# Conditioned RMS-normalised gated GELU feed-forward layer with quantised down projection

A Trainium2 kernel in raw Bass, and a series of changes to it. Each change is traced through the code, then its result is given.

The kernel runs five engine queues over eight batches: batch 0 also prepares the up weights and sums the magnitudes of the down weights, batch 1 also clips, rounds and transposes the down weights, batches 2 to 6 run in a loop, and batch 7 is written out separately. Each up-weight tile is transposed by the tensor engine in four chunks, each into one of three PSUM banks (`WB`), and split into a high and a low fp16 part in `wslots`. The first four tiles stay resident, while the other twelve pass through four ring slots and are stored to and reloaded from `scratch`. Seven block products per tile, each made of three fp16 matmul terms per contraction step, build the up projection; the scalar engine takes snapshots and applies GELU, and the vector engine forms, quantises and rescales the hidden values. Counting semaphores order every hand-over between engines, and DMA completions add 16 to theirs.

## The inputs

The reference program's inputs, by name, type and shape:

~~~text
x: float32 [8, 512, 512]
cond_256: float32 [8, 128]
L0_cond_norm_w: float32 [512, 128]
L0_cond_up_w: float32 [4096, 512]
L0_cond_down_w: float32 [512, 2048]
~~~

## The kernel

This version passes the check below. Parts that the changes do not touch are left out, as marked.

~~~python
import concourse.bass as bass
from concourse import mybir
from contextlib import ExitStack
def gated_ffn_program(nc, x, cond, norm_w, up_w, down_w, out):
    F32, F16, I32 = mybir.dt.float32, mybir.dt.float16, mybir.dt.int32
    ALU, ACT, AX = mybir.AluOpType, mybir.ActivationFunctionType, mybir.AxisListType
    P = nc.NUM_PARTITIONS
    B, T, D = x.shape
    C = cond.shape[1]
    FF = down_w.shape[1]
    KT = D // P
    TT = T // P
    FT = FF // P
    VG = 2
    VC = 3
    LAST = B - 1
    BEFORE = LAST - 1
    H = T // 2
    KP = KT // 2
    MAGIC = 1.5 * 2.0 ** 23
    EXPONENT = 0x7F800000
    TINY = 2.0 ** -100
    W_GAIN = 2.0 ** 10
    H_GAIN = 2.0 ** 6
    RMS_EPS = 1e-6
    QMAX, QMIN, QEPS = 127.0, -128.0, 1e-5
    NA, NB = 7, 7
# ... lines 28 to 31 left out
    W_CHUNKS = [(0, 2), (2, 2), (4, 2), (6, 1)]
    NC = len(W_CHUNKS)
    CHUNK_OF = {A11: 0, S1: 0, S2: 1, S4: 1, A12: 2, S3: 2, A22: 3}
    MIX = 6
    X_CUTS = [(0, 3), (3, 4)]
    K_ORDER = [0, 2, 1, 3]
    KEPT = 4
    RING = 4
    LOADS = (FT - KEPT) // RING
    EARLY = 2
    PAIRS = FT // 2
    PAIR_ORDER = [(EARLY // 2 + i) % PAIRS for i in range(PAIRS)]
    QUANT_FROM = 2
    MAX_GROUPS = [(0, 2), (2, 4), (6, 3), (9, 3), (12, 3), (15, 1)]
    MAX_OPS = 2 * len(MAX_GROUPS) - 1
    MAX_AFTER = {s + n - 1: j for j, (s, n) in enumerate(MAX_GROUPS)}
    DOWN_AFTER = {10: 0, 12: 1, 13: 2, 14: 3}
    STAGED_AT = {0: 0, 1: 1, 3: 2, 5: 3}
    BY_TILE_FROM = 6
    WSTAGE = 3
    SQUARES_AT = {2: (0, 1), 3: (2, 3)}
    RMS_AT, REFINE_AT, NORMALISE_AT = 4, 5, 5
    XT_AT = {6: 0, 7: 1, 8: 2, 11: 3}
    XF_AT = {6: 0, 7: 1, 10: 2, 11: 3}
    XMIX_AT = {8: 0, 12: 1}
    XHI_AT = {8: 0, 9: 1, 12: 2, 13: 3}
    XLO_AT = {9: 0, 10: 1, 13: 2, 14: 3}
    PIECES = 2 * KT
    PC = FF // 2
    DW_SUM = {2 * i: i for i in range(PIECES)}
    DW_CLIP = {1 + i: i for i in range(PIECES)}
    DW_TERN = {2 + i: i for i in range(PIECES)}
# ... lines 64 to 67 left out
    SLOT = 2 * NA * KP * P
    scratch = nc.dram_tensor("w_scratch", (FT - KEPT, P, SLOT), F16, kind="Internal").ap()
    ctx = ExitStack()
    with ctx:
        def sb(name, shape, dt):
            return ctx.enter_context(nc.sbuf_tensor(name, shape, dt))
        def pb(name):
            return ctx.enter_context(nc.psum_tensor(name, [P, 512], F32))
        def sem(name):
            return ctx.enter_context(nc.semaphore(name))
        def at_least(engine, signal, n):
            if not isinstance(n, int) or n > 0:
                engine.wait_ge(signal, n)
# ... lines 81 to 125 left out
        def is_first(b):
            return isinstance(b, int) and b == 0
        def is_final(b):
            return isinstance(b, int) and b == LAST
        def h_tiles(b, s, n):
            at = s * T + (b % 2 * FT * T if s < EARLY else 0)
            return h[:, bass.ds(at, n * T)].rearrange("p (n t) -> p n t", t=T)
        def h_tile(b, s):
            return h_tiles(b, s, 1).rearrange("p n t -> p (n t)")
        def dq_of(b):
            return dq_end if is_final(b) else dq
        def q_of(b, i):
            s = 2 * PAIR_ORDER[i]
            to = q_end if is_final(b) else q[:, :]
            return to[:, s * T:(s + 2) * T].rearrange("p (n t) -> p n t", t=T)
        def slot_of(s):
            return s if s < KEPT else KEPT + (s - KEPT) % RING
        def w_part(s, part, blk, n):
            return wslots[:, slot_of(s), (part * NA + blk) * KP * P:(part * NA + blk + n) * KP * P]
        def w_tile(s, part, blk, kp):
            at = ((part * NA + blk) * KP + kp) * P
            return wslots[:, slot_of(s), at:at + P]
        def wf(s):
            return q32[:, s % 2 * NA * KP * P:(s % 2 + 1) * NA * KP * P].rearrange("p (a n) -> p a n", a=NA)
        def x_part(b, part, kp, blk, n):
            at = b % 2 * (2 * KP * NB * H) + ((part * KP + kp) * NB + blk) * H
            return xT[:, bass.ds(at, n * H)]
        def xf_of(b, kp):
            return xf2 if is_first(b) and kp else xf1[:, :]
        def c_of(b, s, v):
            v = min(v, 1) if is_first(b) else v
            return c_all[:, bass.ds(b * (FT * VC) + (s * VC + v), 1)]
        def scl_of(b, k):
            return scl[:, bass.ds(b + k * B, 1)]
        def x_block(ap, b):
            return ap[b] if isinstance(b, int) else ap[bass.ds(b, 1)].rearrange("o p t d -> p (o t) d")
        def x_tile(ap, b, t):
            return ap[b, :, t, :] if isinstance(b, int) else ap[bass.ds(b, 1), :, t, :].rearrange("o p d -> p (o d)")
        def dw_out(i):
            k, a = divmod(i, 2)
            return dT[:, a * PAIRS:(a + 1) * PAIRS, k * P:(k + 1) * P], \
                Y[i % 2][:, :].bitcast(F16).rearrange("p (f d) -> p f d", d=P)
        BA = [pb("A0"), pb("A1")]
        BB = [pb("B0"), pb("B1")]
        X = pb("X")
        S = pb("S")
        Y = [pb("Y0"), pb("Y1")]
        WB = [S, Y[0], Y[1]]
        LASTY = [BA[0], BA[1], BB[0], BB[1]]
        X0 = [X, BA[1], BB[1], BB[0]]
        consts_ready = sem("consts_ready")
        ident_steps = sem("ident_steps")
        cond_loaded = sem("cond_loaded")
# ... lines 179 to 193 left out
        xn_ready = sem("xn_ready")
        xT_psum = sem("xT_psum")
        xf_ready = sem("xf_ready")
        xmix_steps = sem("xmix_steps")
        xhi_ready = sem("xhi_ready")
        xlo_ready = sem("xlo_ready")
        w_loaded = [sem(f"w_loaded{i}") for i in range(WSTAGE)]
        w_steps = sem("w_steps")
        w_scale_ready = sem("w_scale_ready")
        mix_steps = sem("mix_steps")
        wT_psum = sem("wT_psum")
        whi_ready = sem("whi_ready")
        wlo_psum = sem("wlo_psum")
        wlo0_ready = sem("wlo0_ready")
        wlo_ready = sem("wlo_ready")
        w_stored = [sem(f"w_stored{i}") for i in range(RING)]
        w_in = [sem(f"w_in{i}") for i in range(RING)]
        c_ready = sem("c_ready")
        dw_loaded = [sem(f"dw_loaded{i}") for i in range(2)]
        dw_sums = sem("dw_sums")
        dw_total_psum = sem("dw_total_psum")
        dw_steps = sem("dw_steps")
        dw_scale_ready = sem("dw_scale_ready")
        dw_added = sem("dw_added")
        dw_clipped = sem("dw_clipped")
        dw_rounded = sem("dw_rounded")
        dT_psum = sem("dT_psum")
        dT_ready = sem("dT_ready")
        p1_psum = sem("p1_psum")
        p5_psum = sem("p5_psum")
        u2_psum = sem("u2_psum")
# ... lines 225 to 249 left out
        y_psum = sem("y_psum")
        y_done = sem("y_done")
        xres_loaded = [sem(f"xres_loaded{i}") for i in range(2)]
        ystage_free = [sem(f"ystage_free{i}") for i in range(2)]
        tail_stored = sem("tail_stored")
        block = ctx.enter_context(nc.Block())
        @block.sync
        def _(sp):
            def load_w(p):
                if p >= WSTAGE:
                    sp.wait_ge(mix_steps, MIX * (p - WSTAGE) + 2)
                sp.dma_start(wst[:, p % WSTAGE], up_v[p]).then_inc(w_loaded[p % WSTAGE], 16)
            def store_slot(s):
                sp.wait_ge(wlo0_ready, s + 1)
                sp.wait_ge(wlo_ready, (NC - 1) * (s + 1))
                sp.dma_start(scratch[s - KEPT], wslots[:, slot_of(s), :]).then_inc(w_stored[(s - KEPT) % RING], 16)
            def load_slot(b, s):
                sp.wait_ge(gate_psum, FT * b + (s - RING + 1 if s >= KEPT + RING else s - RING + 1 - KEPT))
                sp.dma_start(wslots[:, slot_of(s), :], scratch[s - KEPT]).then_inc(w_in[(s - KEPT) % RING], 16)
            def load_dw(i, n):
                k, a = divmod(i, 2)
                if n >= 2 and n < PIECES + 2:
                    sp.wait_ge(dw_sums, n - 1)
                elif n >= PIECES + 2:
                    sp.wait_ge(dw_rounded, n - PIECES - 1)
                sp.dma_start(dwb[:, i % 2, :], dw_v[k, a]).then_inc(dw_loaded[i % 2], 16)
            def load_x(b):
                sp.dma_start(xin[:, :, :], x_block(x_v, b)).then_inc(x_loaded, 16)
            def load_xres(b, t):
                sp.dma_start(xres[:, t % 2, :], x_tile(x_v, b, t)).then_inc(xres_loaded[t % 2], 16)
            def store_y(b, t):
                sp.wait_ge(y_done, TT * b + (t + 1))
                sp.dma_start(x_tile(out_v, b, t), ystage[:, t % 2, :]).then_inc(ystage_free[t % 2], 16)
            def batch(b, first=False, final=False):
                load_slot(b, 7)
                if not final:
                    sp.wait_ge(xT_psum, KT * b + KT)
                    load_x(b + 1)
                if first:
# ... lines 289 to 315 left out
                store_y(b - 1, 3)
            sp.dma_start(nw, norm_w.rearrange("(k p) c -> p k c", p=P)).then_inc(norm_w_loaded, 16)
            load_w(0)
            for t in range(TT):
                sp.dma_start(xin[:, t, :], x_tile(x_v, 0, t)).then_inc(x0_loaded[t], 16)
            for p in range(1, WSTAGE):
                load_w(p)
            sp.wait_ge(xT_psum, KT)
            load_x(1)
            load_dw(0, 0)
            load_dw(1, 1)
            for s in range(FT):
                if s + WSTAGE < FT:
                    load_w(s + WSTAGE)
                if s % 2 and s // 2 + 2 < PIECES:
                    load_dw(s // 2 + 2, s // 2 + 2)
                if s >= KEPT:
                    store_slot(s)
            for i in range(RING):
                sp.wait_ge(w_stored[i], 16 * LOADS)
            for s in range(4, 7):
                load_slot(1, s)
            load_dw(0, PIECES)
            load_dw(1, PIECES + 1)
            batch(1, first=True)
            with sp.Fori(2, LAST) as b:
                batch(b)
            batch(LAST, final=True)
            sp.wait_ge(xT_psum, KT * B)
            load_x(LAST)
            for t in range(TT):
                store_y(BEFORE, t)
                if t + 2 < TT:
                    load_xres(BEFORE, t + 2)
            for t in range(TT):
                sp.wait_ge(y_done, TT * LAST + t + 1)
                sp.dma_start(out_v[LAST, :, t, :], ytail[:, t, :]).then_inc(tail_stored, 16)
            for i in range(2):
                sp.wait_ge(ystage_free[i], 16 + 16 * LAST * TT // 2)
            sp.wait_ge(tail_stored, 16 * TT)
        @block.gpsimd
        def _(pool):
            pool.memset(ident[:, :], 0.0).then_inc(ident_steps, 1)
            pool.memset(ones[:, :], 1.0)
            pool.memset(neg_half[:, :], -0.5)
            pool.wait_ge(ident_steps, 1)
            pool.affine_select(out=ident[:, :], in_=ident[:, :], compare_op=ALU.not_equal, fill=1.0,
                               base=0, pattern=[[-1, P]], channel_multiplier=1).then_inc(ident_steps, 1)
            pool.wait_ge(ident_steps, 2)
            pool.tensor_scalar(minus16[:, :], ident[:, :], -1.0, 1.0, ALU.mult, ALU.mult).then_inc(consts_ready, 1)
            pool.tensor_copy(ident16[:, :], ident[:, :]).then_inc(consts_ready, 1)
            def rsqrt(b):
                pool.wait_ge(ms_ready, b + 1)
                pool.tensor_tensor(r_pow[:, :], ms[:, :], neg_half[:, :], ALU.pow).then_inc(pow_ready, 1)
            def w_mix(p):
                f = wf(p)
                done = MIX * p
                pool.wait_ge(w_scale_ready, p + 1)
                if p >= 2:
                    pool.wait_ge(wT_psum, NC * (p - 1))
                pool.tensor_scalar(f[:, A21:A22 + 1, :].rearrange("p a n -> p (a n)"), wst[:, p % WSTAGE, 1, :],
                                   inv_w[:, VG * p + 1:VG * p + 2], 1.0, ALU.mult, ALU.mult).then_inc(mix_steps, 1)
# ... lines 378 to 388 left out
            def gate_second(b, s):
                n = FT * b + (s + 1)
                pool.wait_ge(u3_snap, n)
                pool.wait_ge(p5_snap, n)
                pool.tensor_tensor(snapC[:, s % 2, 0:H], snapC[:, s % 2, 0:H], snapC[:, s % 2, H:T], ALU.add)\
                    .then_inc(gate2_ready, 1)
# ... lines 395 to 412 left out
            def batch(b, first=False, final=False):
                for s in range(FT):
                    gate_second(b if s else b - 1, (s - 1) % FT)
                    if not final:
                        if s == RMS_AT:
                            rsqrt(b + 1)
                        if s in XMIX_AT:
                            x_mix(b + 1, XMIX_AT[s])
                    if first and s in DW_CLIP:
                        down_clip(DW_CLIP[s])
            w_mix(0)
            rsqrt(0)
            w_mix(1)
            for s in range(FT):
# ... lines 427 to 432 left out
                if s in XMIX_AT:
                    x_mix(1, XMIX_AT[s])
            batch(1, first=True)
            with pool.Fori(2, LAST) as b:
                batch(b)
            batch(LAST, final=True)
            gate_second(LAST, FT - 1)
        @block.scalar
        def _(act):
# ... lines 442 to 454 left out
            def x_out(b, j, bank=X):
                k = K_ORDER[j]
                act.wait_ge(xT_psum, KT * b + (j + 1))
                if not is_first(b):
                    act.wait_ge(xlo_ready, 4 * b + (2 if j >= 2 else 0))
                act.activation(xf_of(b, k % KP)[:, k // KP * T:(k // KP + 1) * T], bank[:, :], ACT.Copy,
                               scale=scl_of(b, k)).then_inc(xf_ready, 1)
            def x_high(b, kp, cut):
                blk, n = X_CUTS[cut]
                act.wait_ge(xmix_steps, 8 * b + (4 * kp + (4 if cut else 2)))
                act.activation(x_part(b, 0, kp, blk, n), xf_of(b, kp)[:, blk * H:(blk + n) * H], ACT.Copy)\
                    .then_inc(xhi_ready, 1)
            def w_high(p, c):
                blk, n = W_CHUNKS[c]
                at = NC * p + c
                act.wait_ge(wT_psum, at + 1)
                if p >= KEPT + RING and c == 0:
                    act.wait_ge(w_stored[(p - KEPT) % RING], 16 * ((p - KEPT) // RING))
                    act.wait_ge(gate_psum, p - RING + 1)
                act.activation(w_part(p, 0, blk, n), WB[at % 3][:, 0:n * KP * P], ACT.Copy).then_inc(whi_ready, 1)
            def w_low_first(p):
                blk, n = W_CHUNKS[0]
                act.wait_ge(wlo_psum, p + 1)
                act.activation(w_part(p, 1, blk, n), WB[NC * p % 3][:, 0:n * KP * P], ACT.Copy).then_inc(wlo0_ready, 1)
            def snap_u3(b, s):
                act.wait_ge(u3_psum, FT * b + (s + 1))
                act.activation(snapC[:, s % 2, 0:H], BA[s % 2][:, 0:H], ACT.Copy).then_inc(u3_snap, 1)
            def snap_p1(b, s):
                act.wait_ge(p1_psum, FT * b + (s + 1))
                at_least(act, val_ready, FT * b + (s - 1))
                act.activation(snapPU[:, s % 2, 0:H], BA[s % 2][:, 0:H], ACT.Copy).then_inc(p1_snap, 1)
            def snap_p5(b, s):
                act.wait_ge(p5_psum, FT * b + (s + 1))
                act.activation(snapC[:, s % 2, H:T], BB[s % 2][:, H:T], ACT.Copy).then_inc(p5_snap, 1)
            def snap_u2(b, s):
                act.wait_ge(u2_psum, FT * b + (s + 1))
                act.activation(snapPU[:, s % 2, H:T], BA[s % 2][:, 0:H], ACT.Copy).then_inc(u2_snap, 1)
            def gelu_first(b, s):
                act.wait_ge(gate_psum, FT * b + (s + 1))
                at_least(act, h_ready, FT * b + (s - 1))
                act.activation(g[:, s % 2, 0:H], BA[s % 2][:, 0:H], ACT.Gelu, scale=c_of(b, s, 1))\
                    .then_inc(gelu1_done, 1)
            def gelu_second(b, s):
                act.wait_ge(gate2_ready, FT * b + (s + 1))
                act.activation(g[:, s % 2, H:T], snapC[:, s % 2, 0:H], ACT.Gelu, scale=c_of(b, s, 2))\
                    .then_inc(gelu2_done, 1)
            def add_magic(i):
                pair = h_tiles(LAST, 2 * PAIR_ORDER[i], 2)
                act.wait_ge(qe_clipped, i + 1)
                act.activation(pair, pair, ACT.Copy, bias=MAGIC).then_inc(qe_magic, 1)
            def q_round(i):
                act.wait_ge(qe_magic, (i + 1) // 2)
                act.activation(q_of(LAST, i), h_tiles(LAST, 2 * PAIR_ORDER[i], 2), ACT.Copy, bias=-MAGIC)\
                    .then_inc(qe_ready_act, 1)
            def x_ahead(b, s):
                if s in SQUARES_AT:
                    squares(b, SQUARES_AT[s])
                if s in XF_AT:
                    x_out(b, XF_AT[s])
                if s in XHI_AT:
                    x_high(b, *divmod(XHI_AT[s], 2))
            def batch(b, first=False, final=False):
                for s in range(FT):
# ... lines 518 to 524 left out
                    if not final:
                        x_ahead(b + 1, s)
                    if first and s in DW_TERN:
                        i = DW_TERN[s]
                        act.wait_ge(dT_psum, i + 1)
                        act.activation(*dw_out(i), ACT.Copy).then_inc(dT_ready, 1)
            squares(0)
            for c in range(3):
                w_high(0, c)
            w_low_first(0)
            act.wait_ge(scl_ready, 1)
            for j in range(KT):
                x_out(0, j, X0[j])
            for cut in range(2):
                for kp in range(KP):
                    x_high(0, kp, cut)
            w_high(0, 3)
            for s in range(FT):
                if s > 0:
                    snap_u3(0, s - 1)
                snap_p1(0, s)
                snap_p5(0, s)
                if s + 1 < FT:
                    w_high(s + 1, 0)
                if s > 0:
                    act.wait_ge(c_ready, s)
                    gelu_first(0, s - 1)
                snap_u2(0, s)
                if s + 1 < FT:
                    w_low_first(s + 1)
                    w_high(s + 1, 1)
                if s > 0:
                    gelu_second(0, s - 1)
                if s + 1 < FT:
                    w_high(s + 1, 2)
                x_ahead(1, s)
                if s in DW_SUM:
                    i = DW_SUM[s]
                    act.wait_ge(dw_loaded[i % 2], 16 * (i // 2 + 1))
                    act.activation(dwb[:, i % 2, :], dwb[:, i % 2, :], ACT.Abs, accum_out=dwsum[:, i:i + 1])\
                        .then_inc(dw_sums, 1)
                if s + 1 < FT:
                    w_high(s + 1, 3)
            act.wait_ge(c_ready, FT + VC)
            batch(1, first=True)
            with act.Fori(2, LAST) as b:
                batch(b)
            batch(LAST, final=True)
            snap_u3(LAST, FT - 1)
            gelu_first(LAST, FT - 1)
# ... lines 575 to 579 left out
        def _(dve):
            def rms(b):
                dve.wait_ge(squares_ready, b + 1)
                dve.tensor_scalar(ms[:, :], ss[:, :], 1.0 / D, RMS_EPS, ALU.mult, ALU.add).then_inc(ms_ready, 1)
            def refine(b):
                dve.wait_ge(pow_ready, b + 1)
                dve.tensor_tensor(r_a[:, :], r_pow[:, :], r_pow[:, :], ALU.mult).then_inc(newton_steps, 1)
                dve.wait_ge(newton_steps, 3 * b + 1)
                dve.tensor_tensor(r_b[:, :], r_a[:, :], ms[:, :], ALU.mult).then_inc(newton_steps, 1)
                dve.wait_ge(newton_steps, 3 * b + 2)
                dve.tensor_scalar(r_a[:, :], r_b[:, :], -0.5, 1.5, ALU.mult, ALU.add).then_inc(newton_steps, 1)
                dve.wait_ge(newton_steps, 3 * b + 3)
                dve.tensor_tensor(rstd[:, :], r_pow[:, :], r_a[:, :], ALU.mult).then_inc(rstd_ready, 1)
            def normalise(b):
                dve.wait_ge(rstd_ready, b + 1)
                for t in range(TT):
                    dve.tensor_scalar(xin[:, t, :], xin[:, t, :], rstd[:, t:t + 1], None, ALU.mult).then_inc(xn_ready, 1)
# ... lines 597 to 605 left out
            def x_low(b, kp, cut, nth):
                blk, n = X_CUTS[cut]
                dve.wait_ge(xhi_ready, 4 * b + nth)
                dve.tensor_tensor(x_part(b, 1, kp, blk, n), xf_of(b, kp)[:, blk * H:(blk + n) * H],
                                  x_part(b, 0, kp, blk, n), ALU.subtract).then_inc(xlo_ready, 1)
            def w_scale(p):
                pair = slice(VG * p, VG * p + VG)
                dve.wait_ge(w_loaded[p % WSTAGE], 16 * (p // WSTAGE + 1))
                dve.tensor_reduce(inv_w[:, pair], wst[:, p % WSTAGE, :, :], AX.X, ALU.max,
                                  apply_absolute_value=True).then_inc(w_steps, 1)
                dve.wait_ge(w_steps, 3 * p + 1)
                dve.tensor_scalar(c_w[:, pair], inv_w[:, pair], TINY, 1.0 / W_GAIN, ALU.max, ALU.mult)\
                   .then_inc(w_steps, 1)
                dve.wait_ge(w_steps, 3 * p + 2)
                dve.tensor_scalar(c_w[:, pair].bitcast(I32), c_w[:, pair].bitcast(I32), EXPONENT, None,
                                  ALU.bitwise_and).then_inc(w_steps, 1)
                dve.wait_ge(w_steps, 3 * p + 3)
                dve.reciprocal(inv_w[:, pair], c_w[:, pair]).then_inc(w_scale_ready, 1)
            def w_low(p, c):
                blk, n = W_CHUNKS[c]
                at = NC * p + c
                dve.wait_ge(whi_ready, at + 1)
                dve.tensor_tensor(w_part(p, 1, blk, n), WB[at % 3][:, 0:n * KP * P], w_part(p, 0, blk, n), ALU.subtract)\
                    .then_inc(wlo_ready, 1)
            def c_first(p):
                pair = slice(VG * p, VG * p + VG)
                dve.tensor_scalar(c_all[:, VC * p:VC * p + VG], c_w[:, pair], c_b[:, 0:1], None, ALU.mult)\
                   .then_inc(c_ready, 1)
            def value(b, s):
                n = FT * b + (s + 1)
                dve.wait_ge(val_psum, n)
                dve.wait_ge(u2_snap, n)
                dve.tensor_tensor(h_tile(b, s), BB[s % 2][:, :], snapPU[:, s % 2, :], ALU.add).then_inc(val_ready, 1)
            def hidden(b, s):
                n = FT * b + (s + 1)
                dve.wait_ge(gelu2_done, n)
                dve.wait_ge(val_ready, n)
                dve.scalar_tensor_tensor(out=h_tile(b, s), in0=h_tile(b, s), scalar=c_of(b, s, 0), in1=g[:, s % 2, :],
                                         op0=ALU.mult, op1=ALU.mult).then_inc(h_ready, 1)
            def largest(b, s):
# ... lines 646 to 654 left out
                dve.tensor_reduce(into[:, :], h_tiles(b, first, n).rearrange("p n t -> p t n"), AX.X, ALU.max,
                                  apply_absolute_value=True).then_inc(max_ready, 1)
                if j > 0:
                    dve.wait_ge(max_ready, MAX_OPS * b + 2 * j)
# ... lines 659 to 670 left out
            def q_scale(b, i):
                pair = h_tiles(b, 2 * PAIR_ORDER[i], 2)
                dve.wait_ge(qscale_psum, b + 1)
                dve.tensor_tensor(pair, pair, S[:, :].unsqueeze(1).to_broadcast([P, 2, T]), ALU.mult)\
                   .then_inc(q_scaled, 1)
            def q_round(b, i):
                dve.wait_ge(q_scaled, PAIRS * b + (i + 1))
                dve.tensor_scalar(q_of(b, i), h_tiles(b, 2 * PAIR_ORDER[i], 2), MAGIC, MAGIC, ALU.add, ALU.subtract)\
                   .then_inc(q_rounded, 1)
            def q_clip(b, i):
                dve.wait_ge(q_rounded, PAIRS * b + (i + 1))
                dve.tensor_scalar(q_of(b, i), q_of(b, i), QMAX, QMIN, ALU.min, ALU.max).then_inc(q_ready, 1)
            def qe_clip(i):
                pair = h_tiles(LAST, 2 * PAIR_ORDER[i], 2)
                dve.wait_ge(q_scaled, PAIRS * LAST + (i + 1))
                dve.tensor_scalar(pair, pair, QMAX, QMIN, ALU.min, ALU.max).then_inc(qe_clipped, 1)
            def qe_round(i):
                dve.wait_ge(qe_clipped, i + 1)
                dve.tensor_scalar(q_of(LAST, i), h_tiles(LAST, 2 * PAIR_ORDER[i], 2), MAGIC, MAGIC, ALU.add, ALU.subtract)\
                   .then_inc(qe_ready, 1)
            def y_out(b, t, bank, res, stage):
                dve.wait_ge(dq_ready, b + 1)
                dve.wait_ge(y_psum, TT * b + (t + 1))
                dve.scalar_tensor_tensor(out=stage, in0=bank[:, :], scalar=dq_of(b)[:, t:t + 1], in1=res,
                                         op0=ALU.mult, op1=ALU.add).then_inc(y_done, 1)
            def staged_out(b, t):
                use = 32 * b + 16 * (t // 2 + 1)
                dve.wait_ge(xres_loaded[t % 2], use)
                dve.wait_ge(ystage_free[t % 2], use)
                y_out(b, t, Y[t % 2], xres[:, t % 2, :], ystage[:, t % 2, :])
# ... lines 701 to 709 left out
            def down_round(i):
                dve.wait_ge(dw_clipped, i + 1)
                at_least(dve, dT_psum, i - 1)
                dve.tensor_scalar(tern[:, i % 2, :], dwb[:, i % 2, :], MAGIC, None, ALU.subtract).then_inc(dw_rounded, 1)
            def batch(b, first=False, final=False):
                for s in range(FT):
                    if first and s == 0:
                        down_mean()
                    if s == 1:
# ... lines 719 to 721 left out
                    if not final:
# ... lines 723 to 727 left out
                        if s in XLO_AT:
                            x_low(b + 1, *divmod(XLO_AT[s], 2), XLO_AT[s] + 1)
                    if first and s in DW_TERN:
                        down_round(DW_TERN[s])
                    if 0 <= s - QUANT_FROM < PAIRS:
                        q_scale(b - 1, s - QUANT_FROM)
                        q_round(b - 1, s - QUANT_FROM)
                        q_clip(b - 1, s - QUANT_FROM)
                    if not final and s - 1 in DOWN_AFTER:
                        staged_out(b - 1, DOWN_AFTER[s - 1])
                    of, before = (b, s - 1) if s else (b - 1, FT - 1)
# ... lines 739 to 750 left out
            dve.tensor_reduce(bmax[:, :], scl[:, :].rearrange("p (k b) -> p b k", b=B), AX.X, ALU.max,
                              apply_absolute_value=True).then_inc(scl_steps, 1)
            dve.wait_ge(bmaxT_psum, 1)
            dve.tensor_reduce(brow[:, :], BA[1][0:B, 0:P], AX.X, ALU.max).then_inc(scl_steps, 1)
            rms(0)
            dve.wait_ge(bmax_psum, 1)
            dve.tensor_scalar(c_b[:, :], BA[0][:, 0:B], TINY, 1.0 / H_GAIN, ALU.max, ALU.mult).then_inc(scl_steps, 1)
            dve.wait_ge(scl_steps, 4)
            dve.tensor_scalar(c_b[:, :].bitcast(I32), c_b[:, :].bitcast(I32), EXPONENT, None, ALU.bitwise_and)\
               .then_inc(scl_steps, 1)
            dve.wait_ge(scl_steps, 5)
            dve.reciprocal(inv_b[:, :], c_b[:, :]).then_inc(scl_steps, 1)
            dve.wait_ge(scl_steps, 6)
            dve.tensor_tensor(scl[:, :].rearrange("p (k b) -> p k b", b=B), scl[:, :].rearrange("p (k b) -> p k b", b=B),
                              inv_b[:, :].unsqueeze(1).to_broadcast([P, KT, B]), ALU.mult).then_inc(scl_ready, 1)
            refine(0)
            normalise(0)
            w_scale(1)
            for c in range(1, 3):
                w_low(0, c)
            dve.wait_ge(scl_ready, 1)
            c_first(0)
            for kp in range(KP):
                x_mix_first(kp)
            for cut in range(2):
                for kp in range(KP):
                    x_low(0, kp, cut, KP * cut + kp + 1)
            w_low(0, 3)
            w_scale(2)
            for s in range(FT):
                if s > 0:
                    value(0, s - 1)
                    if s + 2 < FT:
                        w_scale(s + 2)
                if s == RMS_AT:
                    rms(1)
                if s == REFINE_AT:
                    refine(1)
                    normalise(1)
                if s in XLO_AT:
                    x_low(1, *divmod(XLO_AT[s], 2), XLO_AT[s] + 1)
                if s + 1 < FT:
                    c_first(s + 1)
                    w_low(s + 1, 1)
                if s > 0:
                    hidden(0, s - 1)
                    largest(0, s - 1)
                if s + 1 < FT:
                    w_low(s + 1, 2)
                    w_low(s + 1, 3)
            value(0, FT - 1)
            c_rest = c_all[:, FT * VC:B * FT * VC].rearrange("p (b n v) -> p b n v", b=LAST, v=VC)
            for v, of in enumerate((0, 1, 1)):
                dve.tensor_tensor(c_rest[:, :, :, v],
                                  c_w[:, of:FT * VG:VG].unsqueeze(1).to_broadcast([P, LAST, FT]),
                                  c_b[:, 1:B].unsqueeze(2).to_broadcast([P, LAST, FT]), ALU.mult).then_inc(c_ready, 1)
            dve.wait_ge(c_ready, FT + VC)
            batch(1, first=True)
            with dve.Fori(2, LAST) as b:
                batch(b)
            batch(LAST, final=True)
            hidden(LAST, FT - 1)
            largest(LAST, FT - 1)
            quant_scale(LAST)
            for i in range(PAIRS + 1):
# ... lines 816 to 819 left out
                if i < PAIRS:
                    qe_clip(i)
                if i > 0 and i % 2:
                    qe_round(i - 1)
            dve.wait_ge(x_loaded, 16 * B)
# ... lines 825 to 827 left out
        def _(pe):
            def transpose_x(b, j, bank=X):
# ... lines 830 to 834 left out
                for t in range(TT):
                    tr = pe.transpose(bank[:, t * P:(t + 1) * P], xin[:, t, k * P:(k + 1) * P], ident[:, :])
                tr.then_inc(xT_psum, 1)
            def low_done(at):
                p, c = divmod(at, NC)
                if c == 0:
                    pe.wait_ge(wlo0_ready, p + 1)
                else:
                    pe.wait_ge(wlo_ready, (NC - 1) * p + c)
            def subtract_high(p):
                blk, n = W_CHUNKS[0]
                pe.wait_ge(whi_ready, NC * p + 1)
                pe.matmul(WB[NC * p % 3][:, 0:n * KP * P], minus16[:, :], w_part(p, 0, blk, n), start=False, stop=True,
                          skip_group_check=True).then_inc(wlo_psum, 1)
            def transpose_w(p, c):
                blk, n = W_CHUNKS[c]
                at = NC * p + c
                if c == 0:
                    pe.wait_ge(mix_steps, MIX * (p + 1))
                if at >= 3:
                    low_done(at - 3)
                for a in range(n):
                    for kp in range(KP):
                        tr = pe.matmul(WB[at % 3][:, (a * KP + kp) * P:(a * KP + kp + 1) * P],
                                       wf(p)[:, blk + a, kp * P:(kp + 1) * P], ident[:, :], is_transpose=True,
                                       start=(a == 0 and kp == 0), stop=(a == n - 1 and kp == KP - 1),
                                       skip_group_check=True)
                tr.then_inc(wT_psum, 1)
            def transpose_dw(i):
                pe.wait_ge(dw_rounded, i + 1)
                at_least(pe, dT_ready, i - 1)
                for j in range(PAIRS):
                    tr = pe.transpose(Y[i % 2][:, :].bitcast(F16)[:, j * P:(j + 1) * P],
                                      tern[:, i % 2, j * P:(j + 1) * P], ident16[:, :])
                tr.then_inc(dT_psum, 1)
            def product(into, b, s, a, bb, start, done):
                if is_first(b):
                    low_done(NC * s + CHUNK_OF[a])
                for kp in range(KP):
                    high, low = w_tile(s, 0, a, kp), w_tile(s, 1, a, kp)
                    xh, xl = x_part(b, 0, kp, bb, 1), x_part(b, 1, kp, bb, 1)
                    last = kp == KP - 1
                    pe.matmul(into, high, xh, start=(start and kp == 0), stop=False,
                              skip_group_check=not start)
                    pe.matmul(into, high, xl, start=False, stop=False, skip_group_check=not start)
                    mm = pe.matmul(into, low, xh, start=False, stop=last, skip_group_check=not start)
                if done is not None:
                    mm.then_inc(done, 1)
            def p1(b, s):
                at_least(pe, gelu1_done, FT * b + (s - 1))
                product(BA[s % 2][:, 0:H], b, s, A11, B11, True, p1_psum)
            def p5(b, s):
                at_least(pe, val_ready, FT * b + (s - 1))
                product(BB[s % 2][:, H:T], b, s, S1, T1, True, p5_psum)
            def p4(b, s):
                pe.wait_ge(u3_snap, FT * b + (s + 1))
                product(BA[s % 2][:, 0:H], b, s, A22, T4, False, gate_psum)
            def p6(b, s):
                pe.wait_ge(p1_snap, FT * b + (s + 1))
                product(BA[s % 2][:, 0:H], b, s, S2, T2, False, u2_psum)
            def p3(b, s):
                pe.wait_ge(p5_snap, FT * b + (s + 1))
                product(BB[s % 2][:, H:T], b, s, S4, B22, False, None)
            def p2(b, s):
                product(BB[s % 2][:, 0:H], b, s, A12, B21, True, val_psum)
            def p7(b, s):
                pe.wait_ge(u2_snap, FT * b + (s + 1))
                product(BA[s % 2][:, 0:H], b, s, S3, T3, False, u3_psum)
            def transpose_max(b):
# ... lines 904 to 907 left out
                for t in range(TT):
                    tr = pe.transpose(X[:, t * P:(t + 1) * P], m[:, t * P:(t + 1) * P], ident[:, :])
                tr.then_inc(amaxT_psum, 1)
            def spread_scale(b):
                pe.wait_ge(qscale_ready, b + 1)
                for t in range(TT):
                    tr = pe.transpose(S[:, t * P:(t + 1) * P], qscale[:, t:t + 1].to_broadcast([P, P]), ident[:, :])
                tr.then_inc(qscale_psum, 1)
            def down(b, t, bank, steps, first, last):
                of = q_end if is_final(b) else q
                for s in steps:
                    mm = pe.matmul(bank[:, :], of[:, s * T + t * P:s * T + (t + 1) * P], dT[:, s, :],
                                   start=(s == first), stop=(s == last))
                if last in steps:
                    mm.then_inc(y_psum, 1)
            def down_tile(b, t, steps=range(FT)):
                if 0 in steps:
                    pe.wait_ge(q_ready, PAIRS * b + PAIRS)
                    if t >= 2:
                        pe.wait_ge(y_done, TT * b + (t - 1))
                down(b, t, Y[t % 2], steps, 0, FT - 1)
            def batch(b, first=False, final=False):
                pe.wait_ge(xlo_ready, 4 * b + 4)
                for s in range(FT):
                    of, before = (b, s - 1) if s else (b - 1, FT - 1)
                    if s >= KEPT:
                        pe.wait_ge(w_in[(s - KEPT) % RING], b * (16 * LOADS) + 16 * ((s - KEPT) // RING + 1 - LOADS))
                    p1(b, s)
                    if first and s == 0:
                        pe.wait_ge(dw_sums, PIECES)
                        pe.wait_ge(xf_ready, 2 * KT)
                        pe.matmul(X[:, 0:PIECES], ones[:, :], dwsum[:, :], start=True, stop=True).then_inc(dw_total_psum, 1)
                    p5(b, s)
                    p4(of, before)
# ... lines 942 to 944 left out
                        transpose_max(b - 1)
                    p6(b, s)
                    if not final and s in XT_AT:
                        transpose_x(b + 1, XT_AT[s])
                    if first and s in DW_TERN:
                        transpose_dw(DW_TERN[s])
                    p3(b, s)
                    p2(b, s)
                    if s == 1:
                        spread_scale(b - 1)
                    p7(b, s)
                    if not final and s in DOWN_AFTER:
                        if first and s == min(DOWN_AFTER):
                            pe.wait_ge(dT_ready, PIECES)
                        down_tile(b - 1, DOWN_AFTER[s])
            pe.wait_ge(consts_ready, 2)
            pe.wait_ge(norm_w_loaded, 16)
            for k in range(KT):
                pe.transpose(BB[0][:, k * P:(k + 1) * P], nw[:, k, :], ident[:, :])
            pe.wait_ge(cond_loaded, 16)
            pe.transpose(BA[0][:, 0:B], cnd, ident[0:B, 0:B]).then_inc(condT_psum, 1)
            pe.wait_ge(condT_ready, 1)
            for k in range(KT):
                mm = pe.matmul(BB[1][:, k * B:(k + 1) * B], nwT[:, k, :], cndT, start=True, stop=True)
            mm.then_inc(scl_psum, 1)
            pe.wait_ge(scl_steps, 2)
            pe.transpose(BA[1][0:B, 0:P], bmax[:, :], ident[:, :]).then_inc(bmaxT_psum, 1)
            pe.wait_ge(scl_steps, 3)
            pe.transpose(BA[0][:, 0:B], brow[:, :].to_broadcast([B, P]), ident[0:B, 0:B]).then_inc(bmax_psum, 1)
            for c in range(3):
                transpose_w(0, c)
# ... lines 976 to 979 left out
            for s in range(FT):
                if s == 0:
                    pe.wait_ge(xlo_ready, KP)
                p1(0, s)
                p5(0, s)
# ... lines 985 to 988 left out
                if s == 0:
                    pe.wait_ge(xlo_ready, 2 * KP)
                p6(0, s)
                if s + 1 < FT:
# ... lines 993 to 1001 left out
                if s + 1 < FT:
                    transpose_w(s + 1, 3)
            batch(1, first=True)
            with pe.Fori(2, LAST) as b:
                batch(b)
            batch(LAST, final=True)
            down_tile(BEFORE, 0, range(0, FT // 2))
            p4(LAST, FT - 1)
# ... lines 1010 to 1016 left out
            def final_pair(i, t):
                s = 2 * PAIR_ORDER[i]
                down(LAST, t, LASTY[t], (s, s + 1), 2 * PAIR_ORDER[0], 2 * PAIR_ORDER[-1] + 1)
# ... lines 1020 to 1030 left out
_INS = ["x", "cond_256", "L0_cond_norm_w", "L0_cond_up_w", "L0_cond_down_w"]
_OUTS = [((8, 512, 512), "float32")]
def kernel(**inputs):
# ... lines 1034 to 1039 left out
    for name in _INS:
        a = _np.ascontiguousarray(inputs[name])
        arrays[f"in_{name}_dram"] = a
        args.append(nc.dram_tensor(f"in_{name}_dram", a.shape, _mybir.dt.from_np(a.dtype), kind="ExternalInput").ap())
    for i, (shape, dtype) in enumerate(_OUTS):
        dt = _mybir.dt.from_np(_np.dtype(dtype))
        args.append(nc.dram_tensor(f"out_{i}_dram", shape, dt, kind="ExternalOutput").ap())
# ... lines 1047 to 1050 left out
~~~

## The check

Each version is built for the chip and then run in the instruction-level simulator with its race detector on. The run must end, and the outputs must be finite and agree with the reference within bounds. A version can fail by a data race (a PSUM bank conflict among them), a semaphore race, a deadlock, NaN or inf, wrong values, a read of memory that it has not written, or a refusal by the build. The simulator fills memory that was never written with NaN and refuses most reads of bytes that still belong to an earlier tile.

## Change 1, to the kernel above

~~~diff
--- before.py
+++ after.py
@@ -206,7 +206,7 @@
         wlo_psum = sem("wlo_psum")
         wlo0_ready = sem("wlo0_ready")
         wlo_ready = sem("wlo_ready")
-        w_stored = [sem(f"w_stored{i}") for i in range(RING)]
+        w_stored = sem("w_stored")
         w_in = [sem(f"w_in{i}") for i in range(RING)]
         c_ready = sem("c_ready")
         dw_loaded = [sem(f"dw_loaded{i}") for i in range(2)]
@@ -262,7 +262,7 @@
             def store_slot(s):
                 sp.wait_ge(wlo0_ready, s + 1)
                 sp.wait_ge(wlo_ready, (NC - 1) * (s + 1))
-                sp.dma_start(scratch[s - KEPT], wslots[:, slot_of(s), :]).then_inc(w_stored[(s - KEPT) % RING], 16)
+                sp.dma_start(scratch[s - KEPT], wslots[:, slot_of(s), :]).then_inc(w_stored, 16)
             def load_slot(b, s):
                 sp.wait_ge(gate_psum, FT * b + (s - RING + 1 if s >= KEPT + RING else s - RING + 1 - KEPT))
                 sp.dma_start(wslots[:, slot_of(s), :], scratch[s - KEPT]).then_inc(w_in[(s - KEPT) % RING], 16)
@@ -331,8 +331,7 @@
                     load_dw(s // 2 + 2, s // 2 + 2)
                 if s >= KEPT:
                     store_slot(s)
-            for i in range(RING):
-                sp.wait_ge(w_stored[i], 16 * LOADS)
+            sp.wait_ge(w_stored, 16 * (FT - KEPT))
             for s in range(4, 7):
                 load_slot(1, s)
             load_dw(0, PIECES)
@@ -469,7 +468,7 @@
                 at = NC * p + c
                 act.wait_ge(wT_psum, at + 1)
                 if p >= KEPT + RING and c == 0:
-                    act.wait_ge(w_stored[(p - KEPT) % RING], 16 * ((p - KEPT) // RING))
+                    act.wait_ge(w_stored, 16 * (p - KEPT - RING + 1))
                     act.wait_ge(gate_psum, p - RING + 1)
                 act.activation(w_part(p, 0, blk, n), WB[at % 3][:, 0:n * KP * P], ACT.Copy).then_inc(whi_ready, 1)
             def w_low_first(p):
~~~

The change replaces the `RING` semaphores of `w_stored` with one that counts every store to `scratch`, and rewrites both waits as totals. Two things are to be checked: whether the `w_stored` wait in `w_high` proves that tile `p - RING` has left its slot while later stores are in flight, and whether the wait for `16 * (FT - KEPT)` covers every store before `load_slot` reads `scratch`.

For tile 8, `w_high` waits for 16 while stores 4, 5 and 6 can be in flight, and early engine increments of store 5 can stand in for a slow engine of store 4. The count alone is no proof; another chain closes the place. The sync engine issues `store_slot(p - RING)` in iteration `p - 4` and `load_w(p)` in iteration `p - 3`, on one queue, both 128-partition transfers over all 16 DMA engines. The Trainium skill (DMA: Bandwidth & Descriptors) states that an engine's increment lands only after every earlier write of that engine. `w_scale(p)` waits for the full `w_loaded` count, and `w_scale_ready`, `mix_steps` and `wT_psum` carry that to `w_high(p, 0)`. The store has landed, so its slot has been read; `gate_psum` covers the tensor engine's reads.

`sp.wait_ge(w_stored, 16 * (FT - KEPT))` asks for 192. Twelve stores of 16 post exactly 192 altogether, so no increment can stand in for a missing one. `load_slot(1, s)` follows this wait on the same sequencer.

Verdict: it passes the check.

Result: the version passed the check.

## Change 2, on top of change 1

~~~diff
--- before.py
+++ after.py
@@ -854,10 +854,8 @@
                     low_done(at - 3)
                 for a in range(n):
                     for kp in range(KP):
-                        tr = pe.matmul(WB[at % 3][:, (a * KP + kp) * P:(a * KP + kp + 1) * P],
-                                       wf(p)[:, blk + a, kp * P:(kp + 1) * P], ident[:, :], is_transpose=True,
-                                       start=(a == 0 and kp == 0), stop=(a == n - 1 and kp == KP - 1),
-                                       skip_group_check=True)
+                        tr = pe.transpose(WB[at % 3][:, (a * KP + kp) * P:(a * KP + kp + 1) * P],
+                                          wf(p)[:, blk + a, kp * P:(kp + 1) * P], ident[:, :])
                 tr.then_inc(wT_psum, 1)
             def transpose_dw(i):
                 pe.wait_ge(dw_rounded, i + 1)
~~~

The change issues the weight transposes in `transpose_w` through `pe.transpose` instead of `pe.matmul` with `is_transpose=True` and explicit `start` and `stop` flags. Two things are to be checked: whether the written-bits of all chunk 0 columns in `WB` are set when `subtract_high` accumulates with `start=False`, and whether every transposed block is intact in `WB` when `wT_psum` releases `w_high`.

Chunk 0 has two blocks and `KP` is 2, so four transposes of 128 columns fill the 512 columns of its bank. The removed form set `start` only on the first. `pe.transpose` takes no such flag: `spread_scale` refills `S` with it every batch and, once batch 0 is done, no other printed line clears that bank, so each call starts a group of its own. The Trainium skill (PSUM — Partial Sum Buffer) states that a starting matmul clears the written-bits of the whole 2 KiB bank over its quadrants and sets only its own columns. After four calls only columns 384 to 511 are set. `subtract_high`, with `start=False`, adds there and overwrites columns 0 to 383 with minus the high part. `w_low_first` stores that, so in three of the four 128-column pieces the `low` term of `product` cancels `high` times `xh`.

The clearing touches bits and not data. Each call writes its own 128 columns, matmuls complete in program order, and `wT_psum` hangs on the last, so `w_high` copies intact blocks. The high parts are right, the low parts of chunk 0 are wrong in every tile, and the output values are wrong.

Verdict: it gives wrong values.

Result: the version gave wrong values.

~~~text
output 0 (8, 512, 512): relative error 1.896e-01 (under 2e-2 is asked for); farthest at (2, 456, 465): -3.2606704235076904 for -1.8049094676971436
~~~

## Change 3, on top of change 1

~~~diff
--- before.py
+++ after.py
@@ -854,10 +854,8 @@
                     low_done(at - 3)
                 for a in range(n):
                     for kp in range(KP):
-                        tr = pe.matmul(WB[at % 3][:, (a * KP + kp) * P:(a * KP + kp + 1) * P],
-                                       wf(p)[:, blk + a, kp * P:(kp + 1) * P], ident[:, :], is_transpose=True,
-                                       start=(a == 0 and kp == 0), stop=(a == n - 1 and kp == KP - 1),
-                                       skip_group_check=True)
+                        tr = pe.transpose(WB[at % 3][:, (a * KP + kp) * P:(a * KP + kp + 1) * P],
+                                          wf(p)[:, blk + a, kp * P:(kp + 1) * P], ident[:, :])
                 tr.then_inc(wT_psum, 1)
             def transpose_dw(i):
                 pe.wait_ge(dw_rounded, i + 1)
@@ -868,7 +866,7 @@
                 tr.then_inc(dT_psum, 1)
             def product(into, b, s, a, bb, start, done):
                 if is_first(b):
-                    low_done(NC * s + CHUNK_OF[a])
+                    pe.wait_ge(wlo_ready, NC * s + CHUNK_OF[a] + 1)
                 for kp in range(KP):
                     high, low = w_tile(s, 0, a, kp), w_tile(s, 1, a, kp)
                     xh, xl = x_part(b, 0, kp, bb, 1), x_part(b, 1, kp, bb, 1)
@@ -956,7 +954,7 @@
                         if first and s == min(DOWN_AFTER):
                             pe.wait_ge(dT_ready, PIECES)
                         down_tile(b - 1, DOWN_AFTER[s])
-            pe.wait_ge(consts_ready, 2)
+            pe.wait_ge(consts_ready, 1)
             pe.wait_ge(norm_w_loaded, 16)
             for k in range(KT):
                 pe.transpose(BB[0][:, k * P:(k + 1) * P], nw[:, k, :], ident[:, :])
~~~

The change issues `transpose_w`'s transposes through `pe.transpose`, makes `product` wait on `wlo_ready` with `NC` counts per tile, and lowers the `consts_ready` wait to 1. Two things are to be checked: whether `wlo_ready` reaches `NC * s + CHUNK_OF[a] + 1` for each tile that `product` reads, and whether all chunk 0 columns in `WB` have their written-bits set when `subtract_high` accumulates.

The printed `w_low` calls take chunks 1 to 3, so `wlo_ready` stands at 9 once tiles 0 to 2 are complete. `p6(0, 2)` reads `S2`, whose `CHUNK_OF` is 1, and `product` now asks for 4 * 2 + 1 + 1 = 10. The next increment belongs to `w_low(3, 1)`, which needs `whi_ready` of 4 * 3 + 1 + 1 = 14. `w_high(3, 1)` posts that, but the in-order scalar queue has `snap_u2(0, 2)` ahead of it, waiting for `u2_psum` of 3. Only the last matmul of `p6(0, 2)` brings `u2_psum` from 2 to 3. The three engines wait on one another in a ring, and the run deadlocks in the first batch.

Each `pe.transpose` starts its own group, which clears the written-bits of the whole bank. After chunk 0's four calls only the last 128 columns have theirs set, so `subtract_high` overwrites the other 384 with minus the high part. This second fault makes low parts wrong, but it raises no error and shows only when outputs are compared. The run never ends, so the deadlock is met first.

Verdict: it deadlocks.

Result: the version deadlocked.

~~~text
DeadlockException: Deadlock detected!
simulate(): machine quiescent with 33 timeline(s) still parked — deadlock:
  core 0 I-1001: parked on DeviceAcquire { device: Engine { engine: Activation, component: WAIT_STAGE }, role: OTHER, parts: DeviceParts { mask: 65535, mode: 0 } }
  core 0 I-1003: parked on DeviceAcquire { device: Engine { engine: Activation, component: WAIT_STAGE }, role: OTHER, parts: DeviceParts { mask: 65535, mode: 0 } }
  core 0 I-2593: parked on SemWait { wait: SyncWait { sync_type: semaphore, id: 134, ant_name: Some("whi_ready"), wait_mode: sem_ge_imm, wait_value: Some(14), wait_reg: None }, receive_overhead_ns: 7 }
  core 0 I-2595: parked on DeviceAcquire { device: Engine { engine: DVE, component: WAIT_STAGE }, role: OTHER, parts: DeviceParts { mask: 65535, mode: 0 } }
[cut]
~~~
